# A change to a kernel

A Trainium2 kernel in Tile. Each change is traced through the code before it is run; then its result is given, and at the end why.

## The inputs

The reference program's inputs, by name, type and shape:

~~~text
x: float32 [1250, 512]
src: int32 [21250]
dst: int32 [21250]
edge_attr_64: float32 [21250, 64]
L0_gnn_Wq: float32 [512, 2048]
L0_gnn_bq: float32 [2048]
L0_gnn_Wk: float32 [512, 2048]
L0_gnn_bk: float32 [2048]
L0_gnn_Wv: float32 [512, 2048]
L0_gnn_bv: float32 [2048]
L0_gnn_Wskip: float32 [512, 2048]
L0_gnn_bskip: float32 [2048]
L0_gnn_Wlin: float32 [2048, 512]
L0_gnn_blin: float32 [512]
L0_gnn_gamma: float32 [512]
L0_gnn_beta: float32 [512]
L0_ffn_gate_w: float32 [4, 512]
L0_ffn_thr_w: float32 [1, 512]
L0_ffn_fc1_w: float32 [4, 512, 512]
L0_ffn_lora_A: float32 [4, 512, 16]
L0_ffn_lora_B: float32 [4, 16, 512]
L0_ffn_fc2_w: float32 [4, 512, 512]
L1_gnn_u: float32 [1, 16]
L1_gnn_W1: float32 [576, 1024]
L1_gnn_b1: float32 [1024]
L1_gnn_W2: float32 [1024, 512]
L1_gnn_b2: float32 [512]
L1_ffn_Wq: float32 [512, 512]
L1_ffn_bq: float32 [512]
L1_ffn_Wk: float32 [512, 512]
L1_ffn_bk: float32 [512]
L1_ffn_Wv: float32 [512, 512]
L1_ffn_bv: float32 [512]
L1_ffn_Wo: float32 [512, 512]
L1_ffn_bo: float32 [512]
L1_ffn_g1: float32 [512]
L1_ffn_beta1: float32 [512]
L1_ffn_g2: float32 [512]
L1_ffn_beta2: float32 [512]
L1_ffn_Wg: float32 [512, 8]
L1_ffn_bg: float32 [8]
L1_ffn_W1: float32 [8, 512, 256]
L1_ffn_b1: float32 [8, 256]
L1_ffn_W2: float32 [8, 256, 512]
L1_ffn_b2: float32 [8, 512]
~~~

## The kernel

This version passes the check below. Parts that the changes do not touch are left out, as marked.

~~~python
import math
from contextlib import ExitStack
import concourse.bass as bass
import concourse.tile as tile
from concourse import mybir
from concourse._compat import with_exitstack
from concourse.bass import ds
from concourse.masks import make_identity
F32 = mybir.dt.float32
F16 = mybir.dt.float16
I32 = mybir.dt.int32
AF = mybir.ActivationFunctionType
OP = mybir.AluOpType
AX = mybir.AxisListType
PSUM = bass.MemoryType.PSUM
DRAM = bass.MemoryType.DRAM
P = 128
N = 1250
D = 512
NB = 10
NP = NB * P
LAST = N - (NB - 1) * P
E = 21250
EA = 64
EP, EC = 125, 170
WR = 16
NW = NP // WR
WC = 3
WP = 112
# ... lines 30 to 33 left out
AC = 6
MT = 17
BIG = 1e30
EPS = 1e-5
SA = 4.0
SW = 32.0
SP = 4096.0
LE = math.log(256.0)
RS = 65536.0
NPE = 5
# ... lines 44 to 53 left out
def body(ctx: ExitStack, tc: tile.TileContext, A, out, dbg=None):
# ... lines 55 to 57 left out
    consts = ctx.enter_context(tc.tile_pool(name="consts", bufs=1))
    dram = ctx.enter_context(tc.tile_pool(name="dram", bufs=1, space=DRAM))
    psum_es = ctx.enter_context(ExitStack())
    psum = psum_es.enter_context(tc.tile_pool(name="psum", bufs=2, space=PSUM))
    small = ctx.enter_context(tc.tile_pool(name="small", bufs=4))
# ... lines 63 to 66 left out
        nc.vector.scalar_tensor_tensor(lo, src, float(scale), hi, op0=OP.mult, op1=OP.subtract)
# ... lines 68 to 82 left out
        nc.tensor.matmul(ps, lh, rh, start=start, stop=False)
        nc.tensor.matmul(ps, lh, rl, start=False, stop=False)
        nc.tensor.matmul(ps, ll, rh, start=False, stop=stop)
# ... lines 86 to 109 left out
    ident = consts.tile([P, P], F16)
# ... lines 111 to 123 left out
    def edge_windows(cp, x):
# ... lines 125 to 168 left out
        pw = bank("t", "pw")
# ... lines 170 to 221 left out
            one = es.enter_context(tc.tile_pool(name="a1", bufs=1))
# ... lines 223 to 241 left out
    def fold(x, s, es):
        G = x.G
        wes = es.enter_context(ExitStack())
        raws = wes.enter_context(tc.tile_pool(name="fraw", bufs=4, side="right"))
# ... lines 246 to 376 left out
        def rows(wl, h, brow):
# ... lines 378 to 393 left out
        for eng in (nc.sync, nc.scalar, nc.sync, nc.scalar):
# ... lines 395 to 541 left out
    def sparse(es, x):
# ... lines 543 to 546 left out
        U = one.tile([P, NG], F32, name="U")
        ph = one.tile([P, 2, WC, P], F16, name="sph")
# ... lines 549 to 551 left out
        XT = [one.tile([P, 2, WC, 8, WP], F16, name=f"xt{i}") for i in range(2)]
        TT = [one.tile([P, 2, 4, 8, WR, 4], F16, name="TT0")]
        xts = s.xts = [one.tile([P, 8, P], F16, name=f"xts{i}") for i in range(3)]
        XG = []
        def more(es):
            xp = es.enter_context(tc.tile_pool(name="sx", bufs=1))
            XG.extend(xp.tile([P, 2, WC, 2 * D], F16, name=f"xg{i}") for i in range(3))
# ... lines 559 to 580 left out
        def gather(g):
            for w in range(2):
                for c in range(WC):
                    q = 2 * g + w
                    nc.gpsimd.indirect_dma_start(out=XG[g % 4][:WP, w, c], out_offset=None, in_=xr[:, :],
                                                 in_offset=bass.IndirectOffsetOnAxis(ap=IDX[:, c, q:q + 1], axis=0))
        def turn(g):
            nc.sync.dma_start_transpose(XT[g % 2].rearrange("p w c k e -> p (w c k) e"), XG[g % 4][:WP].rearrange("p w c n -> p (w c n)"))
# ... lines 589 to 603 left out
        def soft(g):
            t = TT[g // 4 % 2]
            ps = bank("S", "pS")
            for j in range(4):
                for a, k in ((0, 0), (0, 4), (1, 0)):
                    for w in range(2):
                        q = 2 * (g % 4) + w
                        nc.tensor.matmul(ps[w * 64:w * 64 + 64, :WE], t[:, a, j, q].rearrange("p d h -> p (d h)"),
                                         XT[g % 2][:, w, :, k + j], start=j == 0 and a == 0 and k == 0,
# ... lines 613 to 615 left out
            nc.vector.tensor_tensor_reduce(pe, ps[:, :WE], pe, op0=OP.add, op1=OP.max, scale=1.0, scalar=-BIG, accum_out=mx)
# ... lines 617 to 620 left out
            nc.vector.tensor_scalar(eb, nm, uu, uu, op0=OP.subtract, op1=OP.add)
            den = small.tile([P, 1], F32, name="den")
            nc.scalar.activation(pe, pe, AF.Exp, bias=eb, scale=SC, accum_out=den)
            rc = small.tile([P, 1], F32, name="rc")
            nc.vector.tensor_scalar(den, den, 1e-30, 1.0 / SP, op0=OP.max, op1=OP.mult)
            nc.vector.reciprocal(rc, den)
            p2 = ph
            pv = pe.rearrange("p (c e) -> p c e", c=WC)
            nc.scalar.activation(p2[:, 0, :, :WP], pv, AF.Copy, scale=rc)
            nc.vector.scalar_tensor_tensor(p2[:, 1, :, :WP], pv, rc, p2[:, 0, :, :WP], op0=OP.mult, op1=OP.subtract)
        def turn_p(g):
            nc.sync.dma_start_transpose(PTT[g % 2].rearrange("p a c n -> p (a c) n"), ph.rearrange("p a c n -> p (a c n)"))
        def loop():
            with ExitStack() as es:
# ... lines 635 to 637 left out
                XG.append(one.tile([P, 2, WC, 2 * D], F16, name="xg3"))
                TT.append(one.tile([P, 2, 4, 8, WR, 4], F16, name="TT1"))
# ... lines 640 to 642 left out
                def zgroup(g):
                    pt = PTT[g % 2]
                    ps = bank("z", "pz")
                    for c in range(WC):
                        for a, k in ((0, 0), (0, 1), (1, 0)):
                            for w in range(2):
                                ww = slice(w * 64, w * 64 + 64)
                                nc.tensor.matmul(ps[ww], pt[:WP, a, c, ww], XG[g % 4][:WP, w, c, k * D:(k + 1) * D],
# ... lines 651 to 653 left out
                def turn_z(g):
                    nc.sync.dma_start_transpose(ZT[g // 4 % 2][:, :, g % 4], ZR.pop(g).rearrange("p a n -> p (a n)"))
# ... lines 656 to 660 left out
                def outpart(b, h):
# ... lines 662 to 667 left out
                    if h == 3:
                        biases(ps, GT.pop(b), x.brs)
                        nc.gpsimd.tensor_tensor(FIN[b], FIN[b], bet, op=OP.add)
                def last(b):
                    ps, OUT[b] = PO.pop(b), FIN.pop(b)
                    norm_affine(OUT[b], ps, gam, OUT[b], EPA, "a", tmp=ps)
                def put(b):
                    nc.sync.dma_start(xad[b * P:(b + 1) * P, :], OUT.pop(b))
                iota_i = pe[:, :P].bitcast(I32)
# ... lines 677 to 679 left out
                at = one.tile([P, AC, 2 * EA + 1], F16, name="at")
                nc.vector.memset(at[:, :, 2 * EA:], 1.0)
                WI, WA, RV, GT, OD = {}, {}, {}, {}, {}
                def attr_load(q):
# ... lines 684 to 687 left out
                    if k == 0:
                        RV[b] = nc.sync.value_load(x.sta[0:1, b:b + 1], min_val=0, max_val=E - w * P)
                        WI[b] = two.tile([P, AWIN[0]], I32, name="wi")
                        nc.sync.dma_start(WI[b][:, :w], A["ends"][1, ds(RV[b], P * w)].rearrange("(p c) -> p c", c=w))
                    WA[q] = one.tile([P, AC, EA], F32, name="wa")
                    src = A["edge_attr_64"][ds(RV[b], P * w), :].rearrange("(p c) e -> p c e", c=w)
                    n = min(AC, w - k * AC)
                    nc.sync.dma_start(WA[q][:, :n], src[:, k * AC:k * AC + n])
                def attr_prep(q):
# ... lines 697 to 705 left out
                    split(at[:, :n, :EA], at[:, :n, EA:2 * EA], WA[q][:, :n], SA)
# ... lines 707 to 709 left out
                def attrs(q):
# ... lines 711 to 715 left out
                    for c in range(n):
                        nc.tensor.matmul(pg[:, :2 * EA + 1], OD[q][:, c], at[:, c], start=c == 0, stop=c == n - 1)
# ... lines 718 to 766 left out
    def dense(x):
        with ExitStack() as es:
            fp = es.enter_context(tc.tile_pool(name="gen", bufs=2))
# ... lines 770 to 772 left out
            iota_i = cp.tile([P, N], I32, name="giota_i")
            iota_f = cp.tile([P, N], F16, name="giota_f")
            nc.gpsimd.iota(iota_i, pattern=[[1, N]], base=0, channel_multiplier=0)
# ... lines 776 to 778 left out
            for b in range(NB):
                m = rows_of(b)
                acc = cp.tile([P, N + 2 * EA + 1], F32, name="acc")
                nc.vector.memset(acc, 0.0)
                def chunk(e0, k):
                    ci = fp.tile([P, 2], I32, name="ci")
                    ca = fp.tile([P, EA], F32, name="ca")
                    for q in range(2):
                        nc.sync.dma_start(ci[:k, q:q + 1], A["ends"][1 - q, ds(e0, k)].rearrange("(p c) -> p c", c=1))
                    nc.sync.dma_start(ca[:k], A["edge_attr_64"][ds(e0, k), :])
                    cf_ = fp.tile([P, 2], F32, name="cf_")
                    nc.vector.tensor_copy(cf_[:k], ci[:k])
                    at = fp.tile([P, 2 * EA + 1], F16, name="cat")
                    split(at[:k, :EA], at[:k, EA:2 * EA], ca[:k], SA)
                    nc.vector.memset(at[:k, 2 * EA:], 1.0)
# ... lines 794 to 797 left out
                    osr = fp.tile([P, N], F16, name="cos")
                    nc.vector.tensor_scalar(osr[:k], iota_f[:k], cf_[:k, 1:2], None, op0=OP.is_equal)
                    for o, n in NSL:
                        ps = bank("S", "pF")
# ... lines 802 to 804 left out
                    nc.tensor.matmul(ps[:, :2 * EA + 1], od[:k], at[:k], start=True, stop=True)
                    nc.vector.tensor_tensor(acc[:, N:], acc[:, N:], ps[:, :2 * EA + 1], op=OP.add)
# ... lines 807 to 810 left out
                lt = cp.tile([P, N], F32, name="glt")
                z = cp.tile([P, N], F32, name="gz")
                nc.vector.tensor_scalar(z, acc[:, :N], 0.0, -BIG, op0=OP.is_equal, op1=OP.mult)
                nc.scalar.activation(lt, acc[:, :N], AF.Ln, bias=tiny)
                nc.vector.scalar_tensor_tensor(lt, lt, 1.0 / SC, z, op0=OP.mult, op1=OP.add)
                nc.sync.dma_start(Ls[b * P:(b + 1) * P], lt)
                nc.sync.dma_start(Gs[b * P:(b + 1) * P], acc[:, N:])
        with ExitStack() as es:
            one = es.enter_context(tc.tile_pool(name="q1", bufs=1))
            two = es.enter_context(tc.tile_pool(name="q2", bufs=2))
            U = one.tile([P, NB, 4], F32, name="qU")
            nc.sync.dma_start(U, ud.rearrange("(b p) h -> p b h", p=P))
            xh, xl = (t.rearrange("p w c n -> p (w c n)")[:, :4 * NP].rearrange("p (k n) -> p k n", k=4) for t in x.big)
# ... lines 824 to 828 left out
            ph = one.tile([P, 2, NP], F16, name="qph")
            nc.vector.memset(ph[:, :, N:], 0.0)
            for h in range(4):
                for b in range(NB):
                    bb = slice(b * P, (b + 1) * P)
# ... lines 834 to 840 left out
                    L = one.tile([P, N], F32, name="qL")
                    nc.sync.dma_start(L, Ls[bb])
                    m3 = small.tile([P, 3], F32, name="m3")
                    for k, (n0, n) in enumerate(NSL):
                        ps = bank("S", "qpS")
                        for j in range(4):
                            mm3(ps[:, :n], t[:, 0, j], t[:, 1, j], xh[:, j, n0:n0 + n], xl[:, j, n0:n0 + n], j == 0, j == 3)
                        nc.vector.tensor_tensor_reduce(L[:, n0:n0 + n], ps[:, :n], L[:, n0:n0 + n], op0=OP.add, op1=OP.max,
                                                       scale=1.0, scalar=-BIG, accum_out=m3[:, k:k + 1])
# ... lines 850 to 855 left out
                    nc.vector.tensor_scalar(eb, nm, uu, uu, op0=OP.subtract, op1=OP.add)
                    den = small.tile([P, 1], F32, name="den")
                    nc.scalar.activation(L, L, AF.Exp, bias=eb, scale=SC, accum_out=den)
                    rc = small.tile([P, 1], F32, name="rc")
                    nc.vector.tensor_scalar(den, den, 1e-30, 1.0 / SP, op0=OP.max, op1=OP.mult)
                    nc.vector.reciprocal(rc, den)
                    nc.scalar.activation(ph[:, 0, :N], L, AF.Copy, scale=rc)
                    nc.vector.scalar_tensor_tensor(ph[:, 1, :N], L, rc, ph[:, 0, :N], op0=OP.mult, op1=OP.subtract)
                    pt = one.tile([P, 2, NB, P], F16, name="qPT")
                    for k in range(2):
                        nc.sync.dma_start_transpose(pt[:, k], ph[:, k])
# ... lines 867 to 888 left out
                    if h == 0:
                        nc.scalar.activation(acc, ps, AF.Copy)
# ... lines 891 to 905 left out
    xp = xes.enter_context(tc.tile_pool(name="xsp", bufs=1, side="right"))
    xs = xp.tile([P, NB, D], F32, name="xs")
    yT = late.tile([P, 2, 4, NP], F16)
# ... lines 909 to 920 left out
    m1d = dram.tile([8, P, 2048], F16, name="m1d")
    m2d = dram.tile([8, P, 2048], F16, name="m2d")
    wod = dram.tile([P, 2, 2, 1024], F16, name="wod")
    rowd = dram.tile([NP, 2 * D], I32, name="rowd")
    yd = dram.tile([NP, D], F32, name="yd")
    def load_w(pool, raws, name, src, nk, width, scale=SW, t=None, tag="rw"):
        if t is None:
            t = pool.tile([P, 2, nk, width], F16, name=name)
        step = max(1, 1024 // width)
        for k0 in range(0, nk, step):
# ... lines 931 to 934 left out
            if width > 512:
                for n0 in range(0, width, 512):
                    split(t[:, 0, k0, n0:n0 + 512], t[:, 1, k0, n0:n0 + 512], rr[:, 0, n0:n0 + 512], scale)
            else:
                w = 512 // width
                for k in range(k0, k1, w):
                    split(t[:, 0, k:k + w], t[:, 1, k:k + w], rr[:, k - k0:k - k0 + w], scale)
        return t
    def presplit(pool, raws):
# ... lines 944 to 946 left out
        for e in range(8):
            for src, nk, dst in ((A["L1_ffn_W1"][e], 4, m1d), (A["L1_ffn_W2"][e], 2, m2d)):
                t = load_w(pool, raws, "mws", src, nk, 1024 // nk)
                nc.scalar.dma_start(dst[e], t.rearrange("p a k n -> p (a k n)"))
    def rows2(pool, o, src, scale):
# ... lines 952 to 955 left out
        split(t[:, 0], t[:, 1], r, scale)
# ... lines 957 to 965 left out
    def stage_b(es, raws, f1):
        one = es.enter_context(tc.tile_pool(name="b1", bufs=1))
        two = es.enter_context(tc.tile_pool(name="b2", bufs=2))
        sm = es.enter_context(tc.tile_pool(name="bsm", bufs=4))
# ... lines 970 to 984 left out
        def gate(b):
            bb = slice(b * P, (b + 1) * P)
            pg = bank("S", "pgt")
            for k in range(4):
                mm3(pg[:, :5], yT[:, 0, k, bb], yT[:, 1, k, bb], gws[:, 0, k], gws[:, 1, k], k == 0, k == 3)
            isc = 1.0 / (SA * SW)
            lg = sm.tile([P, 8], F32, name="lg")
            nc.vector.tensor_scalar(lg[:, :5], pg[:, :5], isc, None, op0=OP.mult)
            mx = sm.tile([P, 1], F32, name="gmx")
            nc.vector.tensor_reduce(mx, lg[:, :4], axis=AX.X, op=OP.max)
            nc.vector.tensor_scalar(lg[:, :4], lg[:, :4], mx, None, op0=OP.subtract)
            nc.vector.tensor_scalar(lg[:, 4:5], lg[:, 4:5], -1.0, 80.0, op0=OP.mult, op1=OP.min)
            ex = sm.tile([P, 8], F32, name="gex")
            nc.scalar.activation(ex[:, :5], lg[:, :5], AF.Exp)
            rr = sm.tile([P, 2], F32, name="grr")
            nc.vector.tensor_reduce(rr[:, 0:1], ex[:, :4], axis=AX.X, op=OP.add)
            nc.vector.tensor_scalar(rr[:, 1:2], ex[:, 4:5], 1.0, 4.0, op0=OP.add, op1=OP.mult)
            nc.vector.reciprocal(rr, rr)
            w = sm.tile([P, 4], F32, name="gw4")
            nc.vector.tensor_scalar(w, ex[:, :4], rr[:, 0:1], rr[:, 1:2], op0=OP.mult, op1=OP.subtract)
            nc.vector.tensor_scalar(w, w, 0.0, None, op0=OP.max)
            ws = sm.tile([P, 2], F32, name="gws2")
            nc.vector.tensor_reduce(ws[:, 0:1], w, axis=AX.X, op=OP.add)
            nc.vector.tensor_scalar(ws[:, 1:2], ws[:, 0:1], 0.0, None, op0=OP.is_equal)
            nc.vector.tensor_tensor(ws[:, 0:1], ws[:, 0:1], ws[:, 1:2], op=OP.add)
            nc.vector.reciprocal(ws[:, 0:1], ws[:, 0:1])
            nc.vector.tensor_scalar(w, w, ws[:, 0:1], 1.0 / (SA * SW * SW), op0=OP.mult, op1=OP.mult)
            return w
        for s in range(5):
            n0 = s * 256
            w2 = [gate(2 * s), gate(2 * s + 1)]
# ... lines 1016 to 1019 left out
            for e in range(4):
                hd = two.tile([P, 2, 4, 256], F16, name="hd")
                for m2 in range(2):
                    ps = bank("t", "ph")
# ... lines 1024 to 1029 left out
                for o in range(2):
                    oo = slice(o * P, (o + 1) * P)
# ... lines 1032 to 1037 left out
            for o in range(2):
                b = 2 * s + o
                pl = pls[o][:, :P].rearrange("p (e a r) -> p e a r", e=4, a=2)
                l1 = sm.tile([P, 4, 2, 16], F32, name="l1")
                nc.scalar.activation(l1, pl, AF.Copy)
                l2 = sm.tile([P, 4, 16], F32, name="l2")
                nc.vector.tensor_tensor(l2, l1[:, :, 0], l1[:, :, 1], op=OP.add)
                nc.vector.tensor_tensor(l2, l2, w2[o][:, :, None].to_broadcast([P, 4, 16]), op=OP.mult)
                l2f = l2.rearrange("p e r -> p (e r)")
                lh = sm.tile([P, P], F16, name="lh")
                split(lh[:, :64], lh[:, 64:], l2f, SA)
                pt = psum.tile([P, P], F16, name="ptl", tag="S")
                nc.tensor.transpose(pt, lh, ident)
                lT = sm.tile([P, P], F16, name="lT")
# ... lines 1052 to 1056 left out
    def stage_c(es, raws, b2, be2):
        one = es.enter_context(tc.tile_pool(name="c1", bufs=1, side="right"))
        two = es.enter_context(tc.tile_pool(name="c2", bufs=2, side="right"))
        aggT = one.tile([P, NP], F16, name="aggT")
        agg2 = one.tile([EA + 2, NP], F16, name="agg2")
# ... lines 1062 to 1064 left out
        w1 = load_w(one, raws, "w1", A["L1_gnn_W1"], 4, 1024)
# ... lines 1066 to 1071 left out
        nc.scalar.activation(wa, wr, AF.Copy, scale=SW)
        nc.vector.scalar_tensor_tensor(wbf[:EA], wr[:EA], SW, wa[:EA], op0=OP.mult, op1=OP.subtract)
        rows2(one, wb[EA:EA + 2], A["L1_gnn_b1"], SA * SW)
        w2 = load_w(one, raws, "w2", A["L1_gnn_W2"], 8, D)
# ... lines 1076 to 1083 left out
        for s in range(5):
# ... lines 1085 to 1088 left out
            for m2 in range(4):
                ps = bank("t", "phc")
                for q in range(2):
                    m = 2 * m2 + q
                    mm = slice(m * P, (m + 1) * P)
                    pq = ps[:, q * 256:(q + 1) * 256]
                    for k in range(4):
                        mm3(pq, w1[:, 0, k, mm], w1[:, 1, k, mm],
                            yT[:, 0, k, n0:n0 + 256], yT[:, 1, k, n0:n0 + 256], k == 0, False)
                    nc.tensor.matmul(pq, wa[:, mm], aggT[:, n0:n0 + 256], start=False, stop=False)
                    nc.tensor.matmul(pq, wb[:, m], agg2[:, n0:n0 + 256], start=False, stop=True)
                split_relu(h[:, 0, 2 * m2:2 * m2 + 2], h[:, 1, 2 * m2:2 * m2 + 2], ps.rearrange("p (q n) -> p q n", q=2))
            for o in range(2):
                b = 2 * s + o
                oo = slice(o * P, (o + 1) * P)
                po = bank("fo", "poc")
                for m in range(8):
                    mm3(po, h[:, 0, m, oo], h[:, 1, m, oo], w2[:, 0, m], w2[:, 1, m], m == 0, m == 7)
# ... lines 1107 to 1109 left out
                nc.sync.dma_start(rowd[b * P:(b + 1) * P, D:], xs[:, b].bitcast(I32))
# ... lines 1111 to 1118 left out
    def attention(dl, weights, bqk, vhl, CT, right):
        wq, wk, wv, bv = weights
        with ExitStack() as es:
            at = right.enter_context(tc.tile_pool(name="at1", bufs=4, side="right"))
            big = right.enter_context(tc.tile_pool(name="atbig", bufs=NPE, side="right"))
            sm = right.enter_context(tc.tile_pool(name="dsm", bufs=4, side="right"))
            qes = ExitStack()
            qk = qes.enter_context(tc.tile_pool(name="atqk", bufs=2, side="right"))
            ps3 = es.enter_context(tc.tile_pool(name="psd", bufs=2, space=PSUM))
            KS = [qk.tile([P, 2, NP], F16, name=f"ks{hp}", bufs=1) for hp in range(4)]
            ph = [at.tile([P, 2, NP], F16, name=f"dph{i}", tag="ph") for i in range(4)]
            for t in ph:
                nc.gpsimd.memset(t[:, :, N:], 0.0)
            PTD = [[at.tile([P, 2, NB, 256], F16, name=f"ptd{e}{i}", tag="ptd") for i in range(2)] for e in range(2)]
            CH = ((0, 512), (512, 512), (1024, N - 1024))
            KW = ((0, 512), (512, 512), (1024, NP - 1024))
            HV = [slice(0, 64), slice(64, P)]
            scale = 0.125 / (SA * SW) ** 2
            units = [(bp, hp, j) for bp in range(5) for hp in range(4) for j in range(2)]
            NU = len(units)
            QH, QL = {}, {}
            LG, PE, MN, DEN, RC, AV = {}, {}, {}, {}, {}, {}
            def keys(hp):
                mm = slice(hp * P, (hp + 1) * P)
                kl = PTD[hp // 2][1].rearrange("p a b n -> p (a b n)")[:, hp % 2 * NP:(hp % 2 + 1) * NP]
                ps = ps3.tile([P, 3 * D], F32, name="pk", tag="S")
                for n0, w in KW:
                    nn = slice(n0, n0 + w)
                    for k in range(4):
                        mm3(ps[:, nn], wk[:, 0, k, mm], wk[:, 1, k, mm], yT[:, 0, k, nn], yT[:, 1, k, nn], k == 0, k == 3)
                for e in range(2):
                    split_bias(KS[hp][HV[e], e], kl[HV[e]], ps[HV[e], :NP], bqk[HV[e], 1, hp:hp + 1])
                    nc.sync.dma_start(KS[hp][HV[1 - e], e], kl[HV[e]])
            def queries(bp, g, eng):
                nn = slice(bp * 256, bp * 256 + 256)
                if g == 0:
                    QH[bp] = qk.tile([P, 4, 2, 256], F16, name="qh")
                    QL[bp] = qk.tile([P, 4, 256], F16, name="ql")
                qh, ql = QH[bp], QL[bp]
                ps = ps3.tile([P, D], F32, name="pq", tag="m")
                for q in range(2):
                    mm = slice((2 * g + q) * P, (2 * g + q + 1) * P)
                    for k in range(4):
                        mm3(ps[:, q * 256:(q + 1) * 256], wq[:, 0, k, mm], wq[:, 1, k, mm], yT[:, 0, k, nn], yT[:, 1, k, nn], k == 0, k == 3)
                for e in range(2):
                    for q in range(2):
                        hp = 2 * g + q
                        split_bias(qh[HV[e], hp, e], ql[HV[e], hp], ps[HV[e], q * 256:(q + 1) * 256], bqk[HV[e], 0, hp:hp + 1])
                    eng.dma_start(qh[HV[1 - e], 2 * g:2 * g + 2, e], qh[HV[e], 2 * g:2 * g + 2, e])
            def values(b0, nb, tag="S"):
                ps = ps3.tile([P, 3 * D if tag == "S" else D], F32, name="pv", tag=tag)
                for i in range(nb):
                    bb = slice((b0 + i) * P, (b0 + i + 1) * P)
# ... lines 1172 to 1176 left out
                vh, vl = (vhl[:, b0:b0 + nb, :, a].rearrange("p b h d -> p (b h) d") for a in range(2))
                nc.scalar.activation(vh, pv, AF.Copy, scale=1.0 / SW)
                nc.vector.scalar_tensor_tensor(vl, pv, 1.0 / SW, vh, op0=OP.mult, op1=OP.subtract)
            def logits(t, e):
                if t >= NU:
                    return
                bp, hp, j = units[t]
                bb = slice(j * P, (j + 1) * P)
                ps = LG[t, e] = ps3.tile([P, 3 * D], F32, name="pS", tag="S")
                for n0, n in CH:
                    nc.tensor.matmul(ps[:, n0:n0 + n], QH[bp][:, hp, e, bb], KS[hp][:, e, n0:n0 + n], start=True, stop=False)
                for n0, n in CH:
                    nc.tensor.matmul(ps[:, n0:n0 + n], QL[bp][HV[e], hp, bb], KS[hp][HV[e], e, n0:n0 + n], start=False, stop=True)
            def evac(t, e):
                if t >= NU:
                    return
                if e == 0:
                    MN[t] = sm.tile([P, 2, 2], F32, name="dmn")
                pe = PE[t, e] = big.tile([P, N], F32, name="pe", tag="pe")
                nc.vector.tensor_scalar(pe, LG.pop((t, e))[:, :N], -scale, None, op0=OP.mult, op1=OP.min, accum_out=MN[t][:, 0, e:e + 1])
                nc.vector.tensor_scalar(MN[t][:, 1, e:e + 1], MN[t][:, 0, e:e + 1], LE, None, op0=OP.add)
            def expo(t, e):
                if t >= NU:
                    return
                if e == 0:
                    DEN[t] = sm.tile([P, 2], F32, name="dden")
                pe = PE[t, e]
                nc.scalar.activation(pe, pe, AF.Exp, bias=MN[t][:, 1, e:e + 1], scale=-1.0, accum_out=DEN[t][:, e:e + 1])
            def recip(t):
                if t >= NU:
                    return
                d = DEN.pop(t)
                r = sm.tile([P, 2], F32, name="drc")
                RC[t] = sm.tile([P, 2, 2], F16, name="drs", bufs=6)
                nc.vector.tensor_scalar(d, d, 1.0 / RS, None, op0=OP.mult)
                nc.vector.reciprocal(r, d)
                nc.vector.tensor_copy(RC[t][:, 0], r)
                nc.vector.tensor_tensor(RC[t][:, 1], r, RC[t][:, 0], op=OP.subtract)
            def hi(t, e):
                if t >= NU:
                    return
                pe, p2 = PE[t, e], ph[t % 2 * 2 + e]
                if HI_DVE(t, e):
                    nc.vector.tensor_copy(p2[:, 0, :N], pe)
                else:
                    nc.scalar.activation(p2[:, 0, :N], pe, AF.Copy)
            def low(t, e):
                if t >= NU:
                    return
                pe, p2 = PE.pop((t, e)), ph[t % 2 * 2 + e]
                eng = nc.vector if LO_DVE(t, e) else nc.gpsimd
                eng.tensor_tensor(p2[:, 1, :N], pe, p2[:, 0, :N], op=OP.subtract)
            def turn(t, e):
# ... lines 1230 to 1262 stand in the diff
                queries(0, g, nc.sync)
            values(9, 1, "m")
            for e in range(2):
                logits(0, e)
            for e in range(2):
                evac(0, e)
                expo(0, e)
                logits(1, e)
            recip(0)
            plan = {0: [lambda: keys(2), lambda: values(0, 3)], 1: [lambda: values(3, 2)],
                    2: [lambda: keys(3), lambda: values(5, 2)], 3: [lambda: values(7, 2)]}
            fin = {}
            for bp in range(1, 5):
                for g, dt in ((0, 1 if bp > 1 else 3), (1, 5)):
                    plan.setdefault(8 * (bp - 1) + dt, []).append(lambda bp=bp, g=g: queries(bp, g, nc.sync))
            for bp in range(4):
                for j in range(2):
# ... lines 1280 to 1300 stand in the diff
                hi(t, 0)
                evac(t + 1, 0)
                expo(t + 1, 0)
                logits(t + 2, 0)
                if a2:
                    av(p2, 1)
                hi(t, 1)
                evac(t + 1, 1)
                expo(t + 1, 1)
                logits(t + 2, 1)
                recip(t + 1)
                for e in range(2):
                    turn(t - 1, e)
                for e in range(2):
                    low(t, e)
                if a2:
                    context(p2)
                if a1:
# ... lines 1319 to 1325 stand in the diff
                    t = big.tile([P, N], F32, name="pe", tag="pe")[:, :D]
                    h = big.tile([P, N], F32, name="pe", tag="pe")[:, :D].bitcast(F16).rearrange("p (a n) -> p a n", a=2)
                    nc.sync.dma_start(h.rearrange("p a n -> p (a n)").bitcast(I32), rowd[b * P:(b + 1) * P, :D])
                    nc.vector.tensor_tensor(t, h[:, 0], h[:, 1], op=OP.add)
                    nc.vector.tensor_scalar(t, t, 1.0 / SA, None, op0=OP.mult)
                    nc.sync.dma_start(dbg["x4"][b * P:(b + 1) * P], t)
            return M
    def attn_out(es, CT, ps3, big):
        two = es.enter_context(tc.tile_pool(name="ao2", bufs=2))
        one = es.enter_context(tc.tile_pool(name="ao1", bufs=1))
        sm = es.enter_context(tc.tile_pool(name="aosm", bufs=3))
# ... lines 1337 to 1341 left out
        U, ST, PW, XGT, R = {}, {}, {}, {}, {}
        def fin_load(b):
            U[b] = two.tile([P, D], F32, name="u", bufs=3)
            nc.sync.dma_start(U[b], yd[b * P:(b + 1) * P, :])
        def fin_part(b, ks, first, last):
            bp, j = divmod(b, 2)
            bb = slice(j * P, (j + 1) * P)
            ps, ct = PW[b], CT[bp % 2]
            if first:
                nc.tensor.matmul(ps, ones2, bo[:, 0], start=True, stop=False)
            for k in ks:
                mm3(ps, ct[:, 0, k, bb], ct[:, 1, k, bb], wo[:, 0, k], wo[:, 1, k], False, last and k == ks[-1])
        def fin_mm(b):
            fin_load(b)
            PW[b] = ps3.tile([P, D], F32, name="pwo", tag="m")
            fin_part(b, range(4), True, True)
        def fin_u(b):
            nc.vector.scalar_tensor_tensor(U[b], PW.pop(b), 1.0 / (SA * SW), U[b], op0=OP.mult, op1=OP.add)
            ST[b] = ln_stats(U[b], EPS, "n")
        def fin_norm(b):
            u, (mu, rs) = U.pop(b), ST.pop(b)
            nc.vector.scalar_tensor_tensor(u, u, mu, g1, op0=OP.subtract, op1=OP.mult)
# ... lines 1364 to 1368 left out
        def fin_y(b):
            y = fin_norm(b)
            nc.sync.dma_start_transpose(XGT[b], y)
            nc.sync.dma_start(rowd[b * P:(b + 1) * P, :D], y.bitcast(I32))
        def gate(b, tag="m"):
            n = rows_of(b)
            pt = ps3.tile([P, D], F32, name="prt", tag=tag)
            pg, pR = pt[:, :8], pt[:, 8:16]
            xt = XGT.pop(b)
            for k in range(4):
                mm3(pg, xt[:, k], xt[:, 4 + k], wgs[:, 0, k], wgs[:, 1, k], k == 0, k == 3)
            lg = sm.tile([P, 8], F32, name="mlg")
            nc.vector.scalar_tensor_tensor(lg, pg, 1.0 / (SA * SW), bg, op0=OP.mult, op1=OP.add)
            m8 = sm.tile([P, 8], F32, name="m8")
            nc.vector.max(m8, lg)
            i8 = sm.tile([P, 8], mybir.dt.uint32, name="i8")
            nc.vector.max_index(i8, m8, lg)
            i8f = sm.tile([P, 1], F32, name="i8f")
            nc.vector.tensor_copy(i8f, i8[:, 0:1])
            nc.vector.tensor_scalar(OH[:n, b], io8[:n], i8f[:n], None, op0=OP.is_equal)
            if b:
                nc.tensor.matmul(pR, ones, OS[:, b - 1], start=True, stop=False)
            nc.tensor.matmul(pR, before, OH[:, b], start=b == 0, stop=True)
            if b:
                nc.vector.tensor_tensor(OS[:, b], OS[:, b - 1], OH[:, b], op=OP.add)
            else:
                nc.vector.tensor_copy(OS[:, 0], OH[:, 0])
            r8 = sm.tile([P, 8], F32, name="r8")
            nc.vector.tensor_tensor_reduce(r8, pR, OH[:, b], op0=OP.mult, op1=OP.add, scale=1.0, scalar=0.0,
                                           accum_out=RK[:, 0, b:b + 1])
            nc.vector.tensor_copy(RI[:, 0, b:b + 1], RK[:, 0, b:b + 1])
            nc.vector.tensor_scalar(RI[:, 1, b:b + 1], RI[:, 0, b:b + 1], P - 1, None, op0=OP.bitwise_and)
            nc.vector.tensor_copy(RK[:, 1, b:b + 1], RI[:, 1, b:b + 1])
            if b >= 7:
                nc.vector.tensor_scalar(R[0][:, b], io, RK[:, 1, b:b + 1], None, op0=OP.is_equal)
        def route():
            pT = ps3.tile([P, D], F32, name="prt", tag="m")
            nc.tensor.matmul(pT[:, :8], ones, OS[:, NB - 1], start=True, stop=True)
            rt = big.tile([P, N], F32, name="pe", tag="pe")
            ti = rt[:, 0:8].bitcast(I32)
            ef = rt[0:1, 20:20 + MT]
            hi7, hif, cf = rt[:, 40:40 + NB].bitcast(I32), rt[:, 50:50 + NB], rt[:, 60:60 + NB]
            sc = rt[:, 70:134].rearrange("p (a b) -> p a b", a=4)
            em = rt[0:1, 140:140 + 8 * MT].rearrange("p (a b) -> p a b", a=MT)
            w8 = rt[:, 280:280 + 8 * NB].rearrange("p (a b) -> p a b", a=NB)
            C = rt[:, 400:400 + NB * MT].rearrange("p (a b) -> p a b", a=NB)
            C16 = rt[:, 600:600 + NB * MT // 2].bitcast(F16).rearrange("p (a b) -> p a b", a=NB)
# ... lines 1416 to 1424 left out
            nc.vector.tensor_tensor(w8, OH, off[:, None, :8].to_broadcast([P, NB, 8]), op=OP.mult)
            nc.vector.tensor_reduce(cf, w8, axis=AX.X, op=OP.add)
            nc.vector.tensor_tensor(cf, cf, hif, op=OP.add)
            nc.vector.tensor_tensor(C, tif[:, None, :].to_broadcast([P, NB, MT]), cf[:, :, None].to_broadcast([P, NB, MT]), op=OP.is_equal)
            nc.vector.tensor_tensor(C16, C, tok[:, :, None].to_broadcast([P, NB, MT]), op=OP.mult)
            pk = ps3.tile([P, D], F32, name="prk", tag="m")[:, :MT]
            for b in range(NB):
                nc.tensor.matmul(pk, R[0][:, b], C16[:, b], start=b == 0, stop=b == NB - 1)
            nc.vector.tensor_tensor(em, tif[0:1, :, None].to_broadcast([1, MT, 8]), off[0:1, None, 1:].to_broadcast([1, MT, 8]), op=OP.is_ge)
            nc.vector.tensor_reduce(ef, em, axis=AX.X, op=OP.add)
            nc.vector.tensor_scalar(ix[:, 0], pk, -1.0, 0.0, op0=OP.add, op1=OP.max)
            nc.vector.tensor_scalar(ei, ef, 7.0, None, op0=OP.min)
            fr = rt[:, 700:700 + MT]
            nc.vector.tensor_scalar(fr, pk, 0.0, 4096.0, op0=OP.is_equal, op1=OP.mult)
            nc.vector.scalar_tensor_tensor(ix[:, 1], pk, -1.0, fr, op0=OP.add, op1=OP.add)
# ... lines 1440 to 1477 stand in the diff
            idw = mo.tile([P, P], F16, name="idw")
# ... lines 1479 to 1494 stand in the diff
                ea = nc.scalar.value_load(ei[0:1, t:t + 1], min_val=0, max_val=7)
                ev = nc.tensor.value_load(ei[0:1, t:t + 1], min_val=0, max_val=7)
                wt = WT.pop(t)
                v1 = wt[:, 0].rearrange("p (a k n) -> p a k n", a=2, k=4)
                v2 = wt[:, 1].rearrange("p (a k n) -> p a k n", a=2, k=2)
                ps = pm.tile([P, D], F32, name="pmh", tag="h")
                hf = two.tile([P, 2, P], F32, name="hf")
                hh = two.tile([P, 2, 2, P], F16, name="hh")
                for m in range(2):
                    for k in range(4):
                        mm = slice(m * P, (m + 1) * P)
                        mm3(ps[:, m * P:(m + 1) * P], v1[:, 0, k, mm], v1[:, 1, k, mm], xt[:, k], xt[:, 4 + k], k == 0, k == 3)
                    nc.scalar.activation(hf[:, m], ps[:, m * P:(m + 1) * P], AF.Gelu, bias=b1[:, ds(ea, 1), m], scale=1.0 / (SA * SW))
                split(hh[:, 0], hh[:, 1], hf, SA)
                py = pm.tile([P, D], F32, name="pmy", tag="y")
                for k in range(2):
                    nc.tensor.matmul(py, idw, xg[:, k * D // 2:(k + 1) * D // 2].bitcast(F16), start=k == 0, stop=False)
                for m in range(2):
                    mm3(py, hh[:, 0, m], hh[:, 1, m], v2[:, 0, m], v2[:, 1, m], False, False)
                nc.tensor.matmul(py, ones[:2], b2r[:, ds(ev, 1)].squeeze(1), start=False, stop=True)
                mu, rs = ln_stats(py, EPS * (SA * SW) ** 2, "n")
                nb = small.tile([P, 1], F32, name="nb", tag="nb")
                nc.vector.tensor_scalar(nb, mu, rs, -1.0, op0=OP.mult, op1=OP.mult)
                y = two.tile([P, D], F32, name="ym", bufs=4)
                nc.scalar.activation(y, py, AF.Identity, bias=nb, scale=rs)
                nc.vector.tensor_tensor(y, y, g2, op=OP.mult)
                (nc.gpsimd if t % 2 else nc.vector).tensor_tensor(y, y, xg[:, D:].bitcast(F32), op=OP.add)
                st = nc.gpsimd.indirect_dma_start(out=out, out_offset=bass.IndirectOffsetOnAxis(ap=ix[:, 1, t:t + 1], axis=0),
                                                  in_=y, in_offset=None, bounds_check=N - 1, oob_is_err=False)
# ... lines 1524 to 1534 stand in the diff
                nc.sync.dma_start(dbg[name][b * P:(b + 1) * P], xs[:, b])
        return name in dbg
    def advance(gen):
        next(gen, None)
    nc.vector.memset(OH[:, NB - 1], 0.0)
    io8i = xp.tile([P, 8], I32)
    nc.gpsimd.iota(io8i, pattern=[[1, 8]], base=0, channel_multiplier=0)
    nc.vector.tensor_copy(io8, io8i)
    wg = xp.tile([P, 4, 8], F32)
    nc.sync.dma_start(wg, A["L1_ffn_Wg"].rearrange("(k p) n -> p k n", p=P))
# ... lines 1545 to 1552 left out
    before = late.tile([P, P], F16)
# ... lines 1554 to 1556 left out
    ioi = xp.tile([P, P], I32)
# ... lines 1558 to 1560 left out
    tif = late.tile([P, MT], F32)
    nc.vector.tensor_copy(tif, ioi[:, :MT])
# ... lines 1563 to 1568 left out
    RI = late.tile([P, 2, NB], I32)
    ix = late.tile([P, 2, MT], I32)
    ei = late.tile([1, MT], I32)
    bqk = late.tile([P, 2, 4], F32)
    nc.sync.dma_start(bqk, A["bqkcols"])
    nc.scalar.activation(bqk, bqk, AF.Copy, scale=SA * SW)
    rs_ = ExitStack()
    raws = rs_.enter_context(tc.tile_pool(name="raws", bufs=3, side="right"))
# ... lines 1577 to 1590 left out
    vp = vs.enter_context(tc.tile_pool(name="dvhl", bufs=1))
    vhl = vp.tile([P, NB, 8, 2, 64], F16, name="vhl")
    CT = [vp.tile([P, 2, 4, 256], F16, name=f"ct{i}") for i in range(2)]
    dl = ExitStack()
    weights = attn_weights(vp, dl.enter_context(tc.tile_pool(name="dwqk", bufs=1)), raws)
# ... lines 1596 to 1605 left out
    M = attention(dl, weights, bqk, vhl, CT, ctx)
# ... lines 1607 to 1609 left out
    moe(M)
def _arrays(I):
# ... lines 1612 to 1629 left out
    a["b1cols"] = c(np.asarray(I["L1_ffn_b1"]).reshape(8, 2, P).transpose(2, 0, 1))
    return a
def kernel(**inputs):
# ... lines 1633 to 1641 left out
    o = nc.dram_tensor("out_0_dram", (N, D), F32, kind="ExternalOutput").ap()
# ... lines 1643 to 1646 left out
~~~

## The check

Each version is built for the chip and then run in the instruction-level simulator with its race detector on. The run must end, and the outputs must be finite and agree with the reference within bounds. A version can fail by a data race, a semaphore race, a deadlock, NaN or inf, wrong values, a read of memory that it has not written, or a refusal by the build. The simulator fills memory that was never written with NaN and refuses most reads of bytes that still belong to an earlier tile. Tile gives a tile its slot at its first write; tiles of one tag take their slots in the order in which the code first writes them, while other ready work may be reordered; a deadlock over slots is found when the kernel is built. The race detector takes semaphore waits and drains, with what follows from them, as order. Queue order serves between TensorE's matmuls and transposes, except in the row-tile case below; on another engine it does not order a compute instruction's write after an earlier compute instruction's read, whatever the distance. It also counts as data races, when nothing orders them, two engines on one PSUM bank and 32-partition quadrant, reads included; two matmuls from different row tiles of one tiling mode into one bank and quadrant; and two Pool instructions in which different Q7 cores both read or both write the same 16 partitions, the cores being counted from each operand's start partition. A wait on an engine's compute instruction covers its earlier compute instructions. Most reads of SBUF or PSUM bytes last written under another tensor's name are refused, padding included.

## Change 1, to the kernel above

~~~diff
--- before.py
+++ after.py
@@ -1230,33 +1230,42 @@
                 if t < 0 or t >= NU:
                     return
                 o = t % 2
-                nc.sync.dma_start_transpose(PTD[e][t // 2 % 2][:, :, :, o * P:(o + 1) * P].rearrange("p a c n -> p (a c) n"),
-                                            ph[t % 2 * 2 + e].rearrange("p a n -> p (a n)"))
+                for k in ((slice(0, 1), slice(1, 2)) if t >= NU - 2 else (slice(0, 2),)):
+                    nc.sync.dma_start_transpose(PTD[e][t // 2 % 2][:, k, :, o * P:(o + 1) * P].rearrange("p a c n -> p (a c) n"),
+                                                ph[t % 2 * 2 + e][:, k].rearrange("p a n -> p (a n)"))
+            def factors(ps, rc):
+                for a in range(2):
+                    for e in range(2):
+                        nc.tensor.matmul(ps[HV[e]], rc[:, a, e:e + 1].to_broadcast([P, 64]), ident, start=a == 0, stop=a == 1)
             def av(p, half):
                 if half == 0:
                     AV[p] = ps3.tile([P, D], F32, name="pav", tag="m")
                     for j in range(2):
-                        rc = RC.pop(2 * p + j)
-                        for a in range(2):
-                            for e in range(2):
-                                nc.tensor.matmul(AV[p][HV[e], 256 + j * P:256 + (j + 1) * P], rc[:, a, e:e + 1].to_broadcast([P, 64]), ident,
-                                                 start=a == 0, stop=a == 1)
-                ps, hp = AV[p], p % 4
-                for c in range(5 * half, 5 * half + 5):
+                        factors(AV[p][:, 256 + j * P:256 + (j + 1) * P], RC.pop(2 * p + j))
+                weigh(AV[p][:, :256], p, slice(0, 256), range(5 * half, 5 * half + 5))
+            def weigh(ps, p, cols, chunks):
+                hp = p % 4
+                for c in chunks:
                     n = rows_of(c)
                     for a, k in ((0, 0), (0, 1), (1, 0)):
                         for e in range(2):
-                            nc.tensor.matmul(ps[HV[e], :256], vhl[:n, c, 2 * hp + e, a], PTD[e][p % 2][:n, k, c],
+                            nc.tensor.matmul(ps[HV[e]], vhl[:n, c, 2 * hp + e, a], PTD[e][p % 2][:n, k, c, cols],
                                              start=c == 0 and a == 0 and k == 0, stop=c == NB - 1 and a == 1)
-            def context(p):
+            def context(p, ps=None, j0=0, w=256, eng=None):
                 bp, hp = divmod(p, 4)
-                ps = AV.pop(p)
-                tm = sm.tile([P, 256], F32, name="tm", bufs=1)
-                nc.scalar.activation(tm, ps[:, 256:], AF.Copy, scale=1.0 / RS)
-                nc.vector.tensor_tensor(tm, ps[:, :256], tm, op=OP.mult)
-                ct = CT[bp % 2]
-                nc.scalar.activation(ct[:, 0, hp], tm, AF.Copy)
-                (nc.gpsimd if p < 19 else nc.vector).tensor_tensor(ct[:, 1, hp], tm, ct[:, 0, hp], op=OP.subtract)
+                ps = AV.pop(p) if ps is None else ps
+                tm = sm.tile([P, 256], F32, name="tm", bufs=1)[:, :w]
+                nc.scalar.activation(tm, ps[:, 256:256 + w], AF.Copy, scale=1.0 / RS)
+                nc.vector.tensor_tensor(tm, ps[:, :w], tm, op=OP.mult)
+                ct = CT[bp % 2][:, :, hp, j0:j0 + w]
+                nc.scalar.activation(ct[:, 0], tm, AF.Copy)
+                (eng or nc.gpsimd).tensor_tensor(ct[:, 1], tm, ct[:, 0], op=OP.subtract)
+            def last_av(j):
+                p = NU // 2 - 1
+                ps = ps3.tile([P, D], F32, name="pav", tag="m")
+                factors(ps[:, 256:256 + P], RC.pop(2 * p + j))
+                weigh(ps[:, :P], p, slice(j * P, (j + 1) * P), range(NB))
+                context(p, ps, j * P, P, nc.vector)
             keys(0)
             keys(1)
             for g in range(2):
@@ -1280,21 +1289,24 @@
                     b = 2 * bp + j
                     dj = j * (4 if bp < 3 else 2)
                     for k, dt in (("mm", 11 + dj), ("u", 12 + dj), ("y", 13 + dj), ("gate", 16 + dj)):
-                        plan.setdefault(8 * bp + dt, []).append(lambda k=k, b=b: fin[k](b))
+                        if b < 6 or k != "gate":
+                            plan.setdefault(8 * bp + dt, []).append(lambda k=k, b=b: fin[k](b))
             plan.setdefault(NU + 1, []).append(lambda: fin["rows"]())
+            for b in (8, 9):
+                plan.setdefault(NU - 1, []).append(lambda b=b: fin["load"](b))
             M = Ctx()
             def expert_weights(*es):
                 if es[0] == 0:
                     qes.close()
                     M.w1 = right.enter_context(tc.tile_pool(name="mow", bufs=1, side="right", reuse_waits="tile")).tile([P, 8, 2, 4, 256], F16, name="mw1")
                 for e in es:
-                    nc.gpsimd.dma_start(M.w1[:, e].rearrange("p a k n -> p (a k n)"), m1d[e])
-            for t, es_ in ((NU, range(8)),):
+                    nc.sync.dma_start(M.w1[:, e].rearrange("p a k n -> p (a k n)"), m1d[e])
+            for t, es_ in ((NU + 1, range(8)),):
                 plan.setdefault(t, []).append(lambda es_=es_: expert_weights(*es_))
-            for t in range(NU + 5):
+            for t in range(NU + 2):
                 odd = t % 2
                 p1, p2 = (t - 3) // 2, (t - 4) // 2
-                a1, a2 = odd and 0 <= p1 < 20, not odd and 0 <= p2 < 20
+                a1, a2 = odd and 0 <= p1 < 19, not odd and 0 <= p2 < 19
                 if t == 5:
                     dl.close()
                     fin.update(attn_out(es, CT, ps3, big))
@@ -1319,7 +1331,7 @@
                     av(p1, 0)
                 for f in plan.get(t, ()):
                     f()
-            fin["tail"]()
+            fin["tail"](last_av)
             M.at, M.big, M.sm = at, big, sm
             if "x4" in dbg:
                 for b in range(NB):
@@ -1440,38 +1452,43 @@
         def first_rows():
             R[0] = big.tile([P, N], F32, name="pe", tag="pe").bitcast(F16)[:, :NB * P].rearrange("p (b n) -> p b n", b=NB)
             nc.vector.tensor_tensor(R[0][:, :7], io[:, None, :].to_broadcast([P, 7, P]), RK[:, 1, :7, None].to_broadcast([P, 7, P]), op=OP.is_equal)
-        def tail():
-            pw = ps3.tile([P, 3 * D], F32, name="pw89", tag="S")
-            for b in (8, 9):
-                fin_load(b)
-                PW[b] = pw[:, (b - 8) * D:(b - 7) * D]
-                fin_part(b, range(3), True, False)
-            for b in (8, 9):
+        def tail(last_av):
+            def finish(b):
                 fin_part(b, range(3, 4), False, True)
-            for b in (8, 9):
                 fin_u(b)
                 y = fin_norm(b)
-                nc.sync.dma_start(rowd[b * P:(b + 1) * P, :D], y.bitcast(I32))
+                nc.scalar.dma_start(rowd[b * P:(b + 1) * P, :D], y.bitcast(I32))
                 pt = ps3.tile([P, 8, P], F16, name="ptx", tag="m")
                 for k in range(8):
                     nc.tensor.transpose(pt[:, k], y[:, k * P:(k + 1) * P], ident)
                 nc.scalar.activation(XGT[b][:, :4], pt[:, :4], AF.Copy)
                 nc.vector.tensor_copy(XGT[b][:, 4:], pt[:, 4:])
-                gate(b)
+            pw = ps3.tile([P, 3 * D], F32, name="pw89", tag="S")
+            for b in (8, 9):
+                PW[b] = pw[:, (b - 8) * D:(b - 7) * D]
+                fin_part(b, range(3), True, False)
+            last_av(0)
+            gate(6)
+            gate(7)
+            last_av(1)
+            finish(8)
+            gate(8)
+            finish(9)
+            gate(9)
             route()
-        return {"mm": fin_mm, "u": fin_u, "y": fin_y, "gate": gate, "rows": first_rows, "tail": tail}
+        return {"mm": fin_mm, "u": fin_u, "y": fin_y, "gate": gate, "rows": first_rows, "load": fin_load, "tail": tail}
     def moe(M):
         with ExitStack() as es:
             w1 = M.w1
             wp = es.enter_context(tc.tile_pool(name="mow2", bufs=1, reuse_waits="tile"))
             w2 = wp.tile([P, 8, 2, 2, D], F16, name="mw2")
             for e in range(8):
-                nc.gpsimd.dma_start(w2[:, e].rearrange("p a k n -> p (a k n)"), m2d[e])
+                nc.sync.dma_start(w2[:, e].rearrange("p a k n -> p (a k n)"), m2d[e])
             mo = es.enter_context(tc.tile_pool(name="mo1", bufs=1, reuse_waits="tile"))
             two = es.enter_context(tc.tile_pool(name="mo2", bufs=2, reuse_waits="tile"))
             pm = es.enter_context(tc.tile_pool(name="psm", bufs=2, space=PSUM))
             b1 = mo.tile([P, 8, 2], F32, name="mb1")
-            nc.sync.dma_start(b1, A["b1cols"])
+            nc.scalar.dma_start(b1, A["b1cols"])
             b2r = mo.tile([2, 8, D], F16, name="mb2r")
             rows2(mo, b2r, A["L1_ffn_b2"], SA * SW)
             g2 = row_bcast(mo, "g2", A["L1_ffn_g2"], D)
@@ -1479,16 +1496,21 @@
             nc.vector.tensor_scalar(idw, ident, SW, None, op0=OP.mult)
             XG, XT, WT, OT = {}, {}, {}, {}
             def fetch(t):
-                XG[t] = M.big.tile([P, N], F32, name="pe", tag="pe")[:, :2 * D].bitcast(I32)
+                if t >= MT:
+                    return
+                XG[t] = (M.at.tile([P, 2, NP], F16, name="xmg", tag="ph").rearrange("p a n -> p (a n)")[:, :4 * D].bitcast(I32) if t % 2 else
+                         M.big.tile([P, N], F32, name="pe", tag="pe")[:, :2 * D].bitcast(I32))
                 nc.gpsimd.indirect_dma_start(out=XG[t], out_offset=None, in_=rowd[:, :],
                                              in_offset=bass.IndirectOffsetOnAxis(ap=ix[:, 0, t:t + 1], axis=0))
-                XT[t] = M.at.tile([P, 2, NP], F16, name="xmt", tag="ph").rearrange("p a n -> p (a n)")[:, :D * 2].rearrange("p (k n) -> p k n", k=8)
+            def prepare(t):
+                if t >= MT:
+                    return
+                w = M.at.tile([P, 2, NB, 256], F16, name="wmt", tag="ptd").rearrange("p a b n -> p (a b n)")
+                XT[t], WT[t] = w[:, 4096:].rearrange("p (k n) -> p k n", k=8), w[:, :4096].rearrange("p (w n) -> p w n", w=2)
                 nc.sync.dma_start_transpose(XT[t], XG[t][:, :D].bitcast(F16))
                 ev = nc.vector.value_load(ei[0:1, t:t + 1], min_val=0, max_val=7)
-                wt = M.at.tile([P, 2, NB, 256], F16, name="wmt", tag="ptd").rearrange("p a b n -> p (a b n)")[:, :4096].rearrange("p (w n) -> p w n", w=2)
-                nc.vector.tensor_copy(wt[:, 0], w1[:, ds(ev, 1)].rearrange("p e a k n -> p (e a k n)"))
-                nc.vector.tensor_copy(wt[:, 1], w2[:, ds(ev, 1)].rearrange("p e a k n -> p (e a k n)"))
-                WT[t] = wt
+                nc.vector.tensor_copy(WT[t][:, 0], w1[:, ds(ev, 1)].rearrange("p e a k n -> p (e a k n)"))
+                nc.vector.tensor_copy(WT[t][:, 1], w2[:, ds(ev, 1)].rearrange("p e a k n -> p (e a k n)"))
             puts = []
             def tile_(t):
                 xg, xt = XG.pop(t), XT.pop(t)
@@ -1524,11 +1546,14 @@
                 for q in puts:
                     tc.declare_no_dep(st.ins, q.ins, reason="other rows")
                 puts.append(st)
-            for t in range(MT + 2):
-                if t < MT:
-                    fetch(t)
-                if t >= 2:
-                    tile_(t - 2)
+            for t in range(6):
+                fetch(t)
+            for t in range(3):
+                prepare(t)
+            for t in range(MT):
+                fetch(t + 6)
+                prepare(t + 3)
+                tile_(t)
     def dump(name):
         if name in dbg:
             for b in range(NB):
~~~

### Trace

**Step 1. The hunks in order.**
- `turn`: for t >= NU-2 the transpose is split into two DMAs, one per high/low plane k (`PTD`, `ph`).
- `factors`, `weigh`, `last_av`: `av` is factored out, and pair 19 is done by 128-column halves in a tag "m" tile. `context` takes a width and an engine.
- Plan: gates 6 and 7 leave it, loads of 8 and 9 join at NU-1 = 39, and expert weights move to NU+1 = 41 on the sync queue.
- The loop ends at t = 41, and a1 and a2 stop at pair 18.
- `tail`: gates 6 and 7 run there, then 8 and 9. Queues change and `finish` is new.
- `moe`: weight loads move to sync and `b1` to scalar. Odd `XG` tiles go to tag "ph", while `XT` and `WT` share a "ptd" tile. Fetch runs six ahead and prepare three ahead.

**Step 2. Does `turn` still cover pair 19?** NU = 5·4·2 = 40. The loop calls `turn(t - 1, e)`: t = 39 turns 38 and t = 40 turns 39. Both take two slices. Each covers `ph[..][:, k]`, 1280 columns, into `PTD[e][1][:, k, :, o*P:(o+1)*P]`, 10 chunks of 128. Together they write what one DMA wrote. All are on `nc.sync`, one stream. Covered.

**Step 3. Are pairs 0 to 18 complete at the loop's end?** At t = 39, p1 = 18 and `av(18, 0)` runs. At t = 40, p2 = 18, and `av(18, 1)` and `context(18)` run. At t = 41, p1 = 19 fails `< 19`. Pair 19 belongs to `last_av`. Its `RC.pop(38 + j)` finds RC[38] from `recip(38)` at t = 37 and RC[39] from t = 38. `rc` has six buffers, so both stay live.

**Step 4. PSUM accumulation in `last_av`.** `factors` issues start and stop on `ps[HV[e], 256:384]`. `weigh` then starts on `ps[HV[e], :128]`, the same bank and quadrants. The Trainium skill's PSUM page says a second `first_mm` clears written bits, not data. The factor group has ended by then and TensorE is in order, so nothing is lost. The two e values write column tiles in different quadrants. The `context` reads at `:128` and `256:384` match what was written. `ct[:, 1]` is SBUF and goes to the vector engine. Legal.

**Step 5. Is CT ready for `fin_part(b, range(3), ...)`?** For b = 8 and 9, bp = 4, so this is `CT[0]`. hp 0 to 2 come from contexts 16, 17 and 18, all before `tail`. hp 3 comes from `last_av(0)` for columns 0 to 127 and `last_av(1)` for 128 to 255. `finish(8)` and `finish(9)` come after both.

**Step 6. Slots of U and PSUM.** U has three buffers. At t = 39, `fin_y(7)` was appended to the plan before the loads, so U[7] is popped and then U[8] and U[9] are loaded. In `tail`, `pw89` takes one S slot of two. Tag "m" alternates over pav, prt, prt, pav, ptx, prt, ptx, prt, then prt and prk in `route`, and each is consumed before the second-next one is needed. No cycle appears. The slots of `XGT` are in left-out lines.

**Step 7. What depended on gate 6's old place?** The gate's plan key was 8·bp + 16 + dj. For bp = 3, b = 6 fell at t = 40 and b = 7 at t = 42. The new condition `if b < 6 or k != "gate"` removes both.

The unchanged line `plan.setdefault(NU + 1, []).append(lambda: fin["rows"]())` runs at t = 41, and `range(NU + 2)` reaches 41. `first_rows` there issues:
`nc.vector.tensor_tensor(R[0][:, :7], io[:, None, :]..., RK[:, 1, :7, None]..., op=OP.is_equal)`.
`:7` covers columns 0 to 6.

Question: who writes `RK[:, 1, 6]` before t = 41? The printed writer is in `gate`: `nc.vector.tensor_copy(RK[:, 1, b:b + 1], RI[:, 1, b:b + 1])`. Gates 0 to 5 run at 16, 20, 24, 28, 32 and 36 and write columns 0 to 5. `gate(6)` is now called in `tail(last_av)`, after the whole loop. So column 6 has not been written by any printed line when it is read.

**Step 8. Could scheduling or a later line mend it?** Tile takes dependencies in trace order. The read is traced first, so the gate's write becomes a write after a read and must follow it. No reordering can put `gate(6)` ahead. Afterwards `gate` redoes its own column only under `if b >= 7:`, which skips b = 6. R[0][:, 6] therefore keeps what came from the unwritten column.

It reaches the output path: `route` multiplies `R[0][:, b]` by `C16[:, b]` for b in range(NB). If the column read as NaN, `is_equal` would give zeros and tokens 768 to 895 would be lost from `pk`.

**Step 9. Might a hidden memset write RK?** The declaration of RK is in left-out lines. No printed line presets it, whereas `OH[:, NB - 1]` has a printed memset because its rows are partial. Even a preset would only turn the fault into wrong values, since 128 rows would be ranked from a constant.

**Step 10. MoE slots, because a build deadlock would come first.**
- "pe" has five: even XG tiles 0, 2, 4, then 6 from `fetch(6)` before `tile_(0)`, four live. R[0] and rt end with `route`.
- "ph" has four: 1, 3, 5, then 7 while 1 is live, four live, once the dph tiles are released.
- "ptd" has four: `prepare(0..2)`, then `prepare(3)` before `tile_(0)`, four live.
- Sizes: XG odd uses 2048 of 2560 halves; `w` uses 4096 + 1024 = 5120 of 5120.

Every waiter's release precedes it in code, so the build finds no cycle here.

**Step 11. Queues and DMA writes.** `rowd` is now written from the scalar queue for 8 and 9, and the gathers on gpsimd read it. Tile tracks the DRAM tile and supplies the wait. `b1` on scalar is an ordinary load.

**Step 12. Weighing.** One fault is certain on every schedule: `first_rows` at t = 41 reads `RK[:, 1, 6]` before `gate(6)` in `tail` writes it. A read of unwritten bytes, or of bytes left by an earlier tile in the same space, should stop the run at that instruction. NaN on the way or wrong values from the lost tokens come second, if the read itself were let through. The forecast is a failure by a read of unwritten memory.

Verdict before the run: it reads memory that it has not written, or goes out of bounds (chance of passing: 4 in 100).

### Result

The version read memory that it had not written, or went out of bounds.

~~~text
RuntimeError: Attempt to read data for sbuf tensor RK_22137 (id: 1542) accessed memory that's potentially conflicting with
  - raw_2097 (line 259, id: 212)
~~~

## Trying a fix

Step 7 of the trace found this fault. RK_22137 (id 1542) is the `RK` whose column 6 `first_rows` reads; raw_2097 (line 259, id 212) is likely the earlier owner of those bytes. The repair must end the batch at column 5 and have `gate` build R[0] from 6.

~~~diff
--- before.py
+++ after.py
@@ -1412,5 +1412,5 @@
             nc.vector.tensor_scalar(RI[:, 1, b:b + 1], RI[:, 0, b:b + 1], P - 1, None, op0=OP.bitwise_and)
             nc.vector.tensor_copy(RK[:, 1, b:b + 1], RI[:, 1, b:b + 1])
-            if b >= 7:
+            if b >= 6:
                 nc.vector.tensor_scalar(R[0][:, b], io, RK[:, 1, b:b + 1], None, op0=OP.is_equal)
         def route():
@@ -1452,5 +1452,5 @@
         def first_rows():
             R[0] = big.tile([P, N], F32, name="pe", tag="pe").bitcast(F16)[:, :NB * P].rearrange("p (b n) -> p b n", b=NB)
-            nc.vector.tensor_tensor(R[0][:, :7], io[:, None, :].to_broadcast([P, 7, P]), RK[:, 1, :7, None].to_broadcast([P, 7, P]), op=OP.is_equal)
+            nc.vector.tensor_tensor(R[0][:, :6], io[:, None, :].to_broadcast([P, 6, P]), RK[:, 1, :6, None].to_broadcast([P, 6, P]), op=OP.is_equal)
         def tail(last_av):
             def finish(b):
~~~

Gates 0 to 5 end by t = 36, so `first_rows` at t = 41 reads only written columns. Gates 6 to 9 run in `tail`, after R[0] exists, and each writes its own block; six and four make the ten that `route` reads. No tile or slot is added. The remaining risk is a second fault in the new tail or the MoE prefetch, which this early stop may have hidden, so a pass is likely but not certain. Chance of passing: 77 in 100.

The patched version passed the check.

The run confirms that the patch cures the fault: the batch ends at column 5 and each later gate builds its own block of `R[0]`. Both hunks ran together, and neither is proven alone; the patched version was not run on a chip. It gives up one block of the batched compare, which becomes a separate vector instruction in `gate(6)`. Keeping `gate(6)` in the loop at t = 40 would have been another repair, so the word "must" in the try is too strong. The message names `raw_2097` as the conflicting tile; its line 259 and the declaration of `RK` are among the left-out lines, so how the two came to share bytes is not shown.

## Why change 1 failed

The rule is the check's own: most reads of bytes that still belong to an earlier tile are refused, this vector compare's among them, and a write traced after such a read cannot help it.

The first kernel was protected by gate 6 at 8·3 + 16 = 40, one trip before the read at t = 41. Gate 7 could already come after it, because `if b >= 7:` built its own block of `R[0]`.

A chip would be harmed too (not run): `R[0][:, 6]` would be built from stale values, nothing rebuilds it, and `route` multiplies by it for tokens 768 to 895.

The trace in hindsight. Step 7 decided it: `:7` set against the gates run before t = 41. Step 8 closed the escape, since block 6 is not rebuilt. Step 9 rested on the unseen declaration of `RK`; the refused read fits no preset. Step 12 left open unwritten bytes or an earlier tile's; the message shows the latter. The question that step 6 left open, the slots of `XGT` in left-out lines, is settled by the patched version, which keeps that code and the place of `gate(6)` and passes.

To carry over. When a per-block producer call is moved later, list every read that covers its column, also through a slice such as `:7`, and compare the columns read with the producer calls traced before that read.
